# A change to a kernel

A Trainium2 kernel in raw Bass for eight cores. Each change is traced through the code before it is run; then its result is given, and at the end why.

## The inputs

From the reference program:

~~~python
kernel_name = 'mk_seq_preln_d1_jaxref_1024_cc2df4'
def setup_inputs(seed: int = 0):
    np.random.seed(seed)
    _w = jnp.asarray
    def _L0_attn_setup():
        import jax, jax.numpy as jnp
        import numpy as np
        N_EMBD = 1024
        N_HEAD = 16
        HEAD_SIZE = 64
        LN_EPS = 0.001
        key = jax.random.key(seed)
        ks = jax.random.split(key, 7)
        B, S, D, H, E = (4, 2048, N_EMBD, N_HEAD, HEAD_SIZE)
        x = jax.random.normal(ks[0], (B, S, D), dtype=jnp.float32)
        scale = 1.0 / np.sqrt(D)
        Wq = jax.random.normal(ks[1], (H, D, E), dtype=jnp.float32) * scale
        Wk = jax.random.normal(ks[2], (H, D, E), dtype=jnp.float32) * scale
        Wv = jax.random.normal(ks[3], (H, D, E), dtype=jnp.float32) * scale
        Wo = jax.random.normal(ks[4], (H * E, D), dtype=jnp.float32) * scale
        gamma = jnp.ones((D,), dtype=jnp.float32)
        beta = jnp.zeros((D,), dtype=jnp.float32)
        return {'x': x, 'Wq': Wq, 'Wk': Wk, 'Wv': Wv, 'Wo': Wo, 'gamma': gamma, 'beta': beta}
    _L0_attn_in = _L0_attn_setup()
    def _L0_ffn_setup():
        import jax, jax.numpy as jnp
        import numpy as np
        DIM = 1024
        HIDDEN = 3072
        SCALE = 1.0 / 127.0
        def _dequant(w_int, dtype):
            return w_int.astype(dtype) * jnp.asarray(SCALE, dtype)
        key = jax.random.key(seed)
        k_x, k_g, k_u, k_d = jax.random.split(key, 4)
        x = jax.random.normal(k_x, (4, 2048, DIM), dtype=jnp.float32)
        w_gate = jax.random.randint(k_g, (HIDDEN, DIM), -127, 128, dtype=jnp.int32)
        w_up = jax.random.randint(k_u, (HIDDEN, DIM), -127, 128, dtype=jnp.int32)
        w_down = jax.random.randint(k_d, (DIM, HIDDEN), -127, 128, dtype=jnp.int32)
        return {'x': x, 'w_gate': w_gate, 'w_up': w_up, 'w_down': w_down}
    _L0_ffn_in = _L0_ffn_setup()
    _d = {
        "L0_attn_x": _L0_attn_in["x"],
        "L0_attn_Wq": _L0_attn_in["Wq"],
        "L0_attn_Wk": _L0_attn_in["Wk"],
        "L0_attn_Wv": _L0_attn_in["Wv"],
        "L0_attn_Wo": _L0_attn_in["Wo"],
        "L0_attn_gamma": _L0_attn_in["gamma"],
        "L0_attn_beta": _L0_attn_in["beta"],
        "L0_ffn_w_gate": _L0_ffn_in["w_gate"],
        "L0_ffn_w_up": _L0_ffn_in["w_up"],
        "L0_ffn_w_down": _L0_ffn_in["w_down"],
    }
    _x0 = _d["L0_attn_x"]
    _d["L0_attn_x"] = jax.random.normal(jax.random.fold_in(jax.random.key(seed), 1), (16, 2048, 1024), dtype=_x0.dtype)
    del _x0
    return _d
~~~

## The kernel

This version passes the check below. Parts that the changes do not touch are left out, as marked.

~~~python
import numpy as np
import concourse.bass as bass
import concourse.mybir as mybir
from concourse.alu_op_type import AluOpType
from concourse.bass_utils import run_bass_kernel_spmd
from collections import namedtuple
from contextlib import ExitStack
F32 = mybir.dt.float32
BF16 = mybir.dt.bfloat16
I32 = mybir.dt.int32
ACT = mybir.ActivationFunctionType
AX = mybir.AxisListType
ALU = AluOpType
NCORE = 8
B_TOT = 16
SEQ = 2048
D = 1024
NHC = 24
NCH = 8
LN_EPS_PRE = 1e-5
LN_EPS_3 = 1e-3
QRING = 8
ARING = 16
NPB = 4
FILL = [(x[:-1], int(x[-1])) for x in """q4 q5 q6 q7 b0 k4 nq1 k5 b1 k6 b2 k7 b3 v4 nk1 v5 s1 v6 b4 v7 b5
t0 b6 t1 b7 t2 t3 w0 w1 q0 q1 w2 w3 q2 q3 k0 w4 w5 nq0 k1 k2 k3 w6 w7 v0 nk0 v1 v2 s0 v3""".split()]
TICKS = {"q": 8, "k": 8, "v": 8, "w": 8, "b": 1, "nq": 1, "nk": 1, "t": 4, "s": 1}
LN1_STAT = {("q", 3): (2, 0), ("k", 3): (2, 1), ("q", 5): (1, 2), ("k", 6): (1, 3)}
LN1_R = {("k", 0): (2, 0), ("w", 6): (2, 1), ("q", 6): (1, 2), ("k", 7): (1, 3)}
LN1_Z = {("w", 4): (2, 0), ("w", 7): (2, 1), ("q", 7): (1, 2), ("v", 4): (1, 3)}
LN3_A = {("q", 0): 0, ("q", 2): 1, ("nq", 0): 2, ("v", 0): 3}
LN3_R = {("q", 0): 0, ("q", 2): 1, ("nq", 0): 2, ("v", 0): 3}
LN3_X = {("q", 1): 0, ("q", 3): 1, ("k", 1): 2, ("v", 1): 3}
LN2_S0 = {("w", 2): 0, ("k", 0): 1, ("k", 2): 2, ("v", 2): 3}
LN2_S1 = {("w", 3): 0, ("w", 4): 1, ("k", 3): 2, ("s", 0): 3}
LN2_R = {("w", 3): 0, ("w", 4): 1, ("k", 3): 2, ("s", 0): 3}
LN2_Z = {("q", 2): 0, ("w", 5): 1, ("w", 6): 2, ("v", 3): 3}
TAIL = {0: "b0 b1", 1: "b2 b3 b4", 2: "b5 b6 b7", 3: "w0 w1", 6: "w2 w3", 9: "w4 w5", 12: "w6 w7"}
TAIL_DVE = {0: "b0 b1", 1: "b2 b3 b4", 2: "b5 b6 b7", 3: "w0 w1", 4: "a0", 6: "x0 w2 w3", 7: "s0 a1",
            9: "z0 x1 w4 w5", 10: "s1 a2", 12: "z1 x2 w6 w7", 13: "s2 a3", 15: "z2 x3", 16: "s3", 18: "z3"}
TAIL_ACT = {5: "f0", 8: "g0 f1", 11: "g1 f2", 14: "g2 f3", 17: "g3"}
SEMS = """d_cf d_gb d_cb d_ce d_xin d_xr0 d_xr1 d_xr2 d_x1s0 d_x1s1 d_x1s2 d_z2s d_wo d_zi0 d_zi1
d_wd0 d_wd1 d_wd2 d_xf0 d_xf1 d_xf2 d_o0 d_o1 d_o2 ex sc av mk anc sln inv fmm fed fea sq bnd st1
rln r1 zd st3 r3 xb vs vx st2 r2 z2d tmm tev gmm umm silu hm dmm oadd""".split()
Sems = namedtuple("Sems", SEMS)
# ... lines 46 to 49 left out
    def now(self, name):
        return self.get(name, 0)
def ntiles(g):
    return 4 * (g % 4) + 4
def width(g, tau):
    j = tau - 4 * (g % 4)
    return (512, 0) if j <= 0 else (512 - 128 * j, 128 * j)
def first_step(g):
    return sum(8 * ntiles(c) for c in range(g))
NSTEP = first_step(NCH)
NDUO = NSTEP // 2
TILE_OF = [(g, pr, tau) for g in range(NCH) for pr in range(8) for tau in range(ntiles(g))]
def chunk_of(g, kind, i):
    if kind in ("b", "w"):
        return g - 1
    if kind == "t":
        return g + 1
    if kind in ("q", "k", "v"):
        return g if i >= 4 else g + 1
    return g if i == 1 else g + 1
def here(g, kind, i):
    if kind == "t" and g == NCH - 1:
        return True
    return 0 <= chunk_of(g, kind, i) < NCH
def normed(g):
    return 1 <= g <= NCH
def named(text):
    return [(x[0], int(x[1:])) for x in text.split()]
def order(g):
    if g != NCH - 1:
        return FILL
    rest = [x for x in FILL if x[0] != "t"]
    at = {j: [("t", i)] for i, j in enumerate((("b", 5), ("w", 0), ("w", 2), ("w", 4)))}
    return [y for x in rest for y in [x] + at.get(x, [])]
def ticks(g, kind, i):
    return TICKS[kind] if here(g, kind, i) else min(2, TICKS[kind])
def portions(g):
    items = [(k, i, ticks(g, k, i)) for k, i in order(g)]
    if g < 0 or g >= NCH:
        return [[(k, i, 0, n) for k, i, n in items]]
    steps = [width(g, tau)[0] + 100 for _ in range(8) for tau in range(ntiles(g))]
    left, every = sum(n for _, _, n in items), sum(steps)
    out, at, pos = [], 0, 0
    for m in range(0, len(steps), 2):
        room = -(-left * (steps[m] + steps[m + 1]) // every)
        every -= steps[m] + steps[m + 1]
        duo = []
        while at < len(items) and room > 0:
            k, i, n = items[at]
            take = min(n - pos, room)
            duo.append((k, i, pos, pos + take))
            pos, room, left = pos + take, room - take, left - take
            if pos == n:
                at, pos = at + 1, 0
                if n == 1 and every > 0 and ntiles(g) > 4:
                    break
        out.append(duo)
    return out
PORTIONS = {g: portions(g) for g in range(-1, NCH + 1)}
def ended(g, m):
    return [(kind, i) for kind, i, lo, hi in PORTIONS[g][m] if hi == ticks(g, kind, i)]
def on_act(g, kind):
    return kind in ("q", "k", "v") and (g < 0 or g % 4 < 2 or (g % 4 == 2 and kind == "v"))
GROUPS = [(g, k, i) for g in range(-1, NCH + 1) for k, i in order(g) if here(g, k, i)]
GROUP_NO = {key: f + 1 for f, key in enumerate(GROUPS)}
EMPTIED = [(0, 0)]
for _g, _k, _i in GROUPS:
    _d, _a = EMPTIED[-1]
    EMPTIED.append((_d, _a + 1) if on_act(_g, _k) else (_d + 1, _a))
def kent(seq, c, p):
    if seq == 0:
        return c * 8 + p
    return ((0, 1, 8, 9, 16, 17, 24, 25), (2, 3, 4, 5, 6, 7, 10, 11),
            (12, 13, 14, 15, 18, 19, 20, 21), (22, 23, 26, 27, 28, 29, 30, 31))[c][p]
def vent(seq, t, half):
    if seq == 0:
        return half * 16 + t
    if half == 0:
        return t if t < 4 else t + 4
    return 4 + t if t < 4 else 16 + t
def seq_of(c, kind, i):
    return 16 * c + 8 * (i // 4) + (4 if kind == "k" else 0) + i % 4
def norm_no(c, kind, i):
    return 4 * c + 2 * i + (1 if kind == "nk" else 0)
NORMS = sorted(((norm_no(chunk_of(g, k, i), k, i), (g, k, i)) for g, k, i in GROUPS if k in ("nq", "nk")))
def build_program():
    nc = bass.Bass("TRN2", target_bir_lowering=False, dynamic_dma_scratch_size=8192)
    dx = nc.dram_tensor("x", [2 * SEQ, D], F32, kind="ExternalInput")
    dwq = nc.dram_tensor("wq", [8, 128, D], F32, kind="ExternalInput")
    dwk = nc.dram_tensor("wk", [8, 128, D], F32, kind="ExternalInput")
    dwv = nc.dram_tensor("wv", [8, 128, D], F32, kind="ExternalInput")
    dwo = nc.dram_tensor("wo", [8, 128, D], F32, kind="ExternalInput")
    dwg = nc.dram_tensor("wg", [NHC, 128, D], I32, kind="ExternalInput")
    dwu = nc.dram_tensor("wu", [NHC, 128, D], I32, kind="ExternalInput")
    dwd = nc.dram_tensor("wd", [NHC, 128, D], I32, kind="ExternalInput")
    dgb = nc.dram_tensor("gb", [128, 2 * D], F32, kind="ExternalInput")
    dcb = nc.dram_tensor("cb", [128, 1384], F32, kind="ExternalInput")
    dcf = nc.dram_tensor("cf", [128, 138], F32, kind="ExternalInput")
    dx1 = nc.dram_tensor("x1", [2 * SEQ, D], F32, kind="Internal")
    dz2 = nc.dram_tensor("z2", [2 * SEQ, D], BF16, kind="Internal")
    dout = nc.dram_tensor("o", [2 * SEQ, D], F32, kind="ExternalOutput")
    base = 8320
    def at(name, shape, dtype, offset):
        return nc.alloc_sbuf_tensor_at(name, shape, dtype, offset=base + offset)
# ... lines 154 to 163 left out
    bet = at("bet", [128, D], F32, 167936)
    xin = at("xin", [128, D], F32, 172032)
    zb = at("zb", [128, 4, D], BF16, 176128)
    xr = [at("xr%d" % i, [128, D], F32, 184320 + 4096 * i) for i in range(3)]
# ... lines 168 to 205 left out
    mv1 = [small[:, 18 + 2 * i:20 + 2 * i] for i in range(4)]
# ... lines 207 to 213 left out
    bns = [small[:, 82 + 12 * k:94 + 12 * k] for k in range(3)]
    def onesw(pr):
        return cb[:, 295 - pr:359 - pr]
    def esel(pr):
        return cb[:, 360 + 128 * pr:488 + 128 * pr]
    def qent(g, p):
        return (8 * g + p) % QRING
    def aent(g, p):
        return (8 * g + p) % ARING
    def xbuf(c, i):
        return (xin, xr[0], xr[1], xr[2])[i] if c == 0 else xin
    def rows(dram, c, i):
        t = 4 * c + i
        return dram[128 * t:128 * t + 128, :]
    with ExitStack() as stack:
        ent = stack.enter_context
        s01 = ent(nc.psum_tensor("s01", [128, 2, 512], F32))
        s23 = ent(nc.psum_tensor("s23", [128, 2, 512], F32))
        p4 = ent(nc.psum_tensor("p4", [128, 512], F32))
        p5 = ent(nc.psum_tensor("p5", [128, 512], F32))
        p6 = ent(nc.psum_tensor("p6", [128, 512], F32))
        p7 = ent(nc.psum_tensor("p7", [128, 512], F32))
        spair = [s01, s23]
        fbank = [p6, p7]
# ... lines 238 to 240 left out
        S = Sems(*[ent(nc.semaphore(name)) for name in SEMS])
        d_w = [ent(nc.semaphore("d_w%d" % i)) for i in range(24)]
        d_x0 = [ent(nc.semaphore("d_x0_%d" % i)) for i in range(4)]
# ... lines 244 to 269 left out
        def _(pe):
# ... lines 271 to 273 left out
            def emptied(f):
                if on_act(*GROUPS[f - 1][:2]):
                    pe.wait_ge(S.fea, EMPTIED[f][1])
                else:
                    pe.wait_ge(S.fed, EMPTIED[f][0])
            def all_emptied(f):
                pe.wait_ge(S.fed, EMPTIED[f][0])
                if EMPTIED[f][1]:
                    pe.wait_ge(S.fea, EMPTIED[f][1])
            def project(w_of, rhs_of, lo, hi, bank):
# ... lines 284 to 289 left out
                if hi == 8:
                    last.then_inc(S.fmm, 1)
            def fill(g, kind, i, lo, hi):
                if not here(g, kind, i):
                    return
                f = GROUP_NO[g, kind, i]
                if lo == 0 and f > 2:
                    emptied(f - 2)
                bank = fbank[f % 2]
                if kind in ("q", "k"):
                    w = wq if kind == "q" else wk
                    if lo == 0 and g <= 0 and chunk_of(g, kind, i) == 0:
                        pe.wait_ge(d_w[i + (8 if kind == "k" else 0)], 16)
                    if lo == 0 and (kind, i) == ("q", 0):
                        all_emptied(GROUP_NO[g, "t", 3])
# ... lines 305 to 340 left out
                elif kind == "t":
# ... lines 342 to 350 left out
                    if hi == 4:
                        last.then_inc(S.fmm, 1)
            def scores(step):
                g, pr, tau = TILE_OF[step]
                w, off = width(g, tau)
                if step == first_step(g):
                    all_emptied(GROUP_NO[g - 1, "v", 3])
                elif (pr, tau) == (4, 0):
                    all_emptied(GROUP_NO[g, "s", 1])
                if step >= 2:
                    pe.wait_ge(S.ex, step - 1)
                ke, qe, c = kent(g // 4, tau // 4, pr), qent(g, pr), 128 * (tau % 4)
                for h in range(2):
                    r = slice(64 * h, 64 * h + 64)
                    last = pe.matmul(spair[step % 2][:, h, 0:w], kb[r, ke, c:c + 128],
                                     qb[r, qe, off:off + w], start=True, stop=True,
                                     tile_position=(64 * h, 0), skip_group_check=True)
                last.then_inc(S.sc, 1)
            def values(t):
                g, pr, tau = TILE_OF[t]
                w, off = width(g, tau)
                pe.wait_ge(S.ex, t + 1)
                if tau >= 4 * (g % 4):
                    pe.wait_ge(S.mk, n("mk"))
                if (pr, tau) == (4, 4 * (g % 4)):
                    all_emptied(GROUP_NO[g, "v", 7])
                if tau == 0:
                    if t > 0:
                        pe.wait_ge(S.anc, 8 * g + pr)
                    if pr == 0 and g > 0:
                        pe.wait_ge(S.inv, g)
                end = tau == ntiles(g) - 1
                ve = vent(g // 4, tau, pr // 4)
                for h in range(2):
                    r = slice(64 * h, 64 * h + 64)
                    hc = 128 * (pr % 4) + 64 * h
                    pe.matmul(p4[r, off:off + w], vb[:, ve, hc:hc + 64], pb[t % NPB][:, h, 0:w],
                              start=(tau == 0), stop=end, tile_position=(0, 64 * h),
                              skip_group_check=True)
                for h in range(2):
                    r = slice(64 * h, 64 * h + 64)
                    last = pe.matmul(p5[r, off:off + w], onesw(pr), pb[t % NPB][:, h, 0:w],
                                     start=(pr == 0 and tau == 0), stop=(pr == 7 and end),
                                     tile_position=(0, 64 * h), skip_group_check=True)
                last.then_inc(S.av, 1)
            for kind, i, lo, hi in PORTIONS[-1][0]:
                fill(-1, kind, i, lo, hi)
            for g in range(NCH):
                for m, portion in enumerate(PORTIONS[g]):
                    step = first_step(g) + 2 * m
                    scores(step)
                    scores(step + 1)
                    if step >= 2:
                        values(step - 2)
                        values(step - 1)
                    for kind, i, lo, hi in portion:
                        fill(g, kind, i, lo, hi)
            for t in range(NSTEP - 2, NSTEP):
                values(t)
            def turn(c, i):
                pe.wait_ge(d_zi[i % 2], n("zi%d" % (i % 2), 16))
                if n("turn") > 2:
                    pe.wait_ge(S.tev, n.now("turn") - 2)
                elif n.now("turn") == 1:
                    all_emptied(len(GROUPS))
                tb = fbank[i % 2][:].bitcast(BF16)
                for dc in range(8):
                    last = pe.transpose(tb[:, 128 * dc:128 * dc + 128],
                                        zi[i % 2][:, 128 * dc:128 * dc + 128], ident)
                last.then_inc(S.tmm, 1)
# ... lines 421 to 459 left out
        def _(v):
            n = Tally()
            v.wait_ge(S.d_cf, 16)
            def norm_stats(src, parts, half):
                st = v.bn_stats(parts[:, 6 * half:6 * half + 6], src[:, 512 * half:512 * half + 512])
                if half == 1:
                    st.then_inc(S.bnd, 1)
                    n("bnd")
            def norm_sums(parts, mv, done):
                v.wait_ge(S.bnd, n.now("bnd"))
                v.bn_aggr(mv, parts).then_inc(done, 1)
            def stats1(c, i):
                t = 4 * c + i
                if c == 0:
                    v.wait_ge(d_x0[i], 16)
                else:
                    v.wait_ge(S.d_xin, 16 * (t - 3))
                if t > 0:
                    v.wait_ge(S.st1, t)
                for half in range(2):
                    norm_stats(xbuf(c, i), bns[0], half)
                norm_sums(bns[0], mv1[t % 4], S.st1)
            def z_of(c, i):
                t = 4 * c + i
                v.wait_ge(S.r1, t + 1)
                if c > 0:
                    v.wait_ge(S.fmm, GROUP_NO[c - 2, "t", i])
                v.tensor_scalar(zb[:, i, :], xbuf(c, i)[:], mv1[t % 4][:, 0:1], r1s[t % 16],
                                ALU.subtract, ALU.mult).then_inc(S.zd, 1)
            def evac(g, kind, i):
                f = GROUP_NO[g, kind, i]
                c = chunk_of(g, kind, i)
                bank = fbank[f % 2]
                v.wait_ge(S.fmm, f)
                if kind == "q":
                    v.tensor_copy(qb[:, qent(c, i), :], bank[:]).then_inc(S.fed, 1)
                elif kind == "k":
                    v.tensor_copy(kb[:, kent(c // 4, c % 4, i), :], bank[:]).then_inc(S.fed, 1)
                elif kind == "v":
                    half, t = divmod(i, 4)
# ... lines 500 to 546 left out
            def ln3_a(t):
                if t == 0:
                    v.wait_ge(S.d_gb, 32)
                v.wait_ge(S.st3, t + 1)
                v.scalar_tensor_tensor(yb[:], yb[:], mv3[t % 2][:, 0:1], gam[:], ALU.subtract,
                                       ALU.mult).then_inc(S.vx, 1)
                n("vx")
            def ln3_x(t):
                v.wait_ge(S.r3, t + 1)
                v.wait_ge(S.xb, t + 1)
                v.wait_ge(S.vx, n.now("vx"))
                v.scalar_tensor_tensor(xr[t % 3][:], yb[:], r3s[t % 2], xr[t % 3][:], ALU.mult,
                                       ALU.add).then_inc(S.vx, 1)
                n("vx")
            def ln2_s(t, half):
                if half == 0:
                    v.wait_ge(S.vx, 2 * (t + 1))
                    if t > 0:
                        v.wait_ge(S.st2, t)
                norm_stats(xr[t % 3], bns[2], half)
                if half == 1:
                    norm_sums(bns[2], mv2[t % 2], S.st2)
            def ln2_z(t):
                v.wait_ge(S.r2, t + 1)
                if t > 0:
                    v.wait_ge(S.d_z2s, 16 * t)
                v.tensor_scalar(z2b[:], xr[t % 3][:], mv2[t % 2][:, 0:1], r2s[t % 2],
                                ALU.subtract, ALU.mult).then_inc(S.z2d, 1)
            def after(g, kind, i):
                key = (kind, i)
                if here(g, kind, i) and not on_act(g, kind):
                    evac(g, kind, i)
                if normed(g):
                    if key in LN3_A:
                        ln3_a(4 * (g - 1) + LN3_A[key])
                    if key in LN3_X:
                        ln3_x(4 * (g - 1) + LN3_X[key])
                    if key in LN2_S0:
                        ln2_s(4 * (g - 1) + LN2_S0[key], 0)
                    if key in LN2_S1:
                        ln2_s(4 * (g - 1) + LN2_S1[key], 1)
                    if key in LN2_Z:
                        ln2_z(4 * (g - 1) + LN2_Z[key])
                if key in LN1_STAT:
                    d, j = LN1_STAT[key]
                    if 1 <= g + d < NCH:
                        stats1(g + d, j)
                if key in LN1_Z:
                    d, j = LN1_Z[key]
                    if 1 <= g + d < NCH:
                        z_of(g + d, j)
            stats1(0, 0)
            for i in range(1, 4):
                stats1(0, i)
                z_of(0, i - 1)
            z_of(0, 3)
            for kind, i in ended(-1, 0):
                after(-1, kind, i)
            v.wait_ge(S.d_cb, 16)
            for m in range(NDUO + 2):
                if m >= 2:
                    t = 2 * m - 3
# ... lines 609 to 621 left out
                    g = TILE_OF[2 * m][0]
                    for kind, i in ended(g, m - first_step(g) // 2):
                        after(g, kind, i)
            def tail(kind, i):
                t = 4 * (NCH - 1) + i
                if kind in ("b", "w"):
                    evac(NCH, kind, i)
                elif kind == "a":
                    ln3_a(t)
                elif kind == "x":
                    ln3_x(t)
                elif kind == "s":
                    ln2_s(t, 0)
                    ln2_s(t, 1)
                elif kind == "z":
                    ln2_z(t)
# ... lines 638 to 658 left out
        def _(a):
# ... lines 660 to 663 left out
            def rsqrt(out, var, tmp, eps, done):
                a.activation(tmp, var, ACT.Ln, bias=eps, scale=1.0).then_inc(S.rln, 1)
                a.wait_ge(S.rln, n("rln"))
                a.activation(out, tmp, ACT.Exp, scale=-0.5).then_inc(done, 1)
            def r1_of(c, i):
                t = 4 * c + i
                a.wait_ge(S.st1, t + 1)
                rsqrt(r1s[t % 16], mv1[t % 4][:, 1:2], lnt[0][t % 2], eps1, S.r1)
            def r3_of(t):
                a.wait_ge(S.st3, t + 1)
                rsqrt(r3s[t % 2], mv3[t % 2][:, 1:2], lnt[1][t % 2], eps3, S.r3)
            def r2_of(t):
                a.wait_ge(S.st2, t + 1)
                rsqrt(r2s[t % 2], mv2[t % 2][:, 1:2], lnt[2][t % 2], eps1, S.r2)
            def evac(g, kind, i):
                f = GROUP_NO[g, kind, i]
                bank = fbank[f % 2]
                a.wait_ge(S.fmm, f)
                c = chunk_of(g, kind, i)
                if kind == "q":
                    out = qb[:, qent(c, i), :]
                elif kind == "k":
                    out = kb[:, kent(c // 4, c % 4, i), :]
                else:
                    half, t = divmod(i, 4)
                    out = vb[:, vent(c // 4, 4 * (c % 4) + t, half), :]
                a.activation(out, bank[:], ACT.Copy).then_inc(S.fea, 1)
            def after(g, kind, i):
                key = (kind, i)
                if here(g, kind, i) and on_act(g, kind):
                    evac(g, kind, i)
                if normed(g) and key in LN3_R:
                    r3_of(4 * (g - 1) + LN3_R[key])
                if normed(g) and key in LN2_R:
                    r2_of(4 * (g - 1) + LN2_R[key])
                if key in LN1_R:
                    d, j = LN1_R[key]
                    if 1 <= g + d < NCH:
                        r1_of(g + d, j)
            for i in range(4):
                r1_of(0, i)
            for kind, i in ended(-1, 0):
                after(-1, kind, i)
            for m in range(NDUO + 2):
                t = 2 * m - 3
                if m >= 2 and TILE_OF[t][1:] == (7, ntiles(TILE_OF[t][0]) - 1):
                    g = TILE_OF[t][0]
# ... lines 711 to 730 left out
                    g = TILE_OF[2 * m][0]
                    for kind, i in ended(g, m - first_step(g) // 2):
                        after(g, kind, i)
            def turned(c, i):
                a.wait_ge(S.tmm, n("turn"))
                a.activation(z2t[c % 2][:, :, 128 * i:128 * i + 128],
                             fbank[i % 2][:].bitcast(BF16).rearrange("p (d t) -> p d t", d=8),
                             ACT.Copy).then_inc(S.tev, 1)
# ... lines 739 to 756 left out
        def _(g_):
# ... lines 758 to 761 left out
            for half in range(2):
# ... lines 763 to 766 left out
                for i in range(4):
                    g_.dma_start(wv[:, half, 2 * i:2 * i + 2, :].rearrange("p a b -> p (a b)"),
                                 dwv[4 * half + i, :, :]).then_inc(d_w[16 + 4 * half + i], 16)
            g_.dma_start(cb[:, 360:1384], dcb[:, 360:1384]).then_inc(S.d_ce, 16)
            for i in range(8):
                g_.dma_start(wo[:, i, :], dwo[i, :, :]).then_inc(S.d_wo, 16)
            def after(g, kind, i):
                if here(g, kind, i) and kind in ("q", "k"):
                    j = seq_of(chunk_of(g, kind, i), kind, i)
                    if j >= 4:
                        g_.wait_ge(S.fmm, GROUP_NO[NORMS[j // 4 - 1][1]])
                    f = GROUP_NO[g, kind, i]
                    if on_act(g, kind):
                        g_.wait_ge(S.fea, EMPTIED[f][1])
                    else:
                        g_.wait_ge(S.fed, EMPTIED[f][0])
                    c = chunk_of(g, kind, i)
                    src = qb[:, qent(c, i), :] if kind == "q" else kb[:, kent(c // 4, c % 4, i), :]
                    g_.tensor_tensor(sqb[:, i % 4, :], src, src, ALU.mult).then_inc(S.sq, 1)
                if normed(g) and kind == "w" and i % 2:
                    t = 4 * (g - 1) + i // 2
                    if t == 0:
                        g_.wait_ge(S.d_gb, 32)
                    g_.wait_ge(S.fed, EMPTIED[GROUP_NO[g, kind, i]][0])
                    g_.tensor_tensor(xr[t % 3][:], xr[t % 3][:], bet[:], ALU.add).then_inc(S.xb, 1)
            def ffn_weight(b):
                if b < 48:
                    src = dwu if b % 2 else dwg
                    g_.dma_start(fw[b][:], src[b // 2, :, :]).then_inc(d_w[b // 2], 16)
                else:
                    g_.dma_start(fw[b][:], dwd[b - 48, :, :]).then_inc(d_wd[(b - 48) // 8], 16)
            FREES = {("q", 7): (12, 16), ("k", 7): (16, 20), ("v", 7): (20, 28)}
            for g in range(-1, NCH):
# ... lines 800 to 827 left out
        def _(y):
# ... lines 829 to 832 left out
            def load_x(t):
                y.wait_ge(S.zd, 1 if t == 4 else t)
                if t < 4 * NCH:
                    y.dma_start(xin[:], rows(dx, 0, t)).then_inc(S.d_xin, 16)
            def load_xr(t):
                if t < 4 * NCH:
                    y.dma_start(xr[t % 3][:], rows(dx, 0, t)).then_inc(d_xr[t % 3], 16)
# ... lines 840 to 845 left out
            def load_zi(u):
                if u < 4 * NCH:
                    y.dma_start(zi[u % 2][:], rows(dz2, 0, u)).then_inc(d_zi[u % 2], 16)
            def store_x1(t):
                y.wait_ge(S.vx, 2 * (t + 1))
                y.dma_start(rows(dx1, 0, t), xr[t % 3][:]).then_inc(d_x1s[t % 3], 16)
            def store_z2(t):
                y.wait_ge(S.z2d, t + 1)
                y.dma_start(rows(dz2, 0, t), z2b[:]).then_inc(S.d_z2s, 16)
                y.wait_ge(d_x1s[t % 3], 16 * (t // 3 + 1))
                load_xr(t + 3)
            for g in range(-1, NCH):
                if g == NCH - 1:
                    y.wait_ge(S.zd, 4 * NCH)
                    y.wait_ge(S.d_z2s, 16 * 4)
                    load_zi(0)
                    load_zi(1)
                for m in range(len(PORTIONS[g])):
                    for key in ended(g, m):
                        if g == NCH - 1 and key in (("t", 0), ("t", 1)):
                            y.wait_ge(S.fmm, GROUP_NO[(g,) + key])
                            load_zi(2 + key[1])
                        if normed(g) and key in LN3_X:
                            store_x1(4 * (g - 1) + LN3_X[key])
                        if normed(g) and key in LN2_Z:
                            store_z2(4 * (g - 1) + LN2_Z[key])
                        if key in LN1_Z:
                            d, j = LN1_Z[key]
                            if 1 <= g + d < NCH:
                                load_x(4 * (g + d) + j + 1)
            def load_xf(u):
                if u < 4 * NCH:
                    y.dma_start(xr[u % 3][:], rows(dx1, 0, u)).then_inc(d_xf[u % 3], 16)
            for i in range(2, 4):
                y.wait_ge(S.fmm, GROUP_NO[NCH - 1, "t", i])
                load_zi(2 + i)
            for i in range(4):
# ... lines 883 to 899 left out
_NC_CACHE = [None]
# ... lines 901 to 912 left out
    bet = np.asarray(inputs["L0_attn_beta"], dtype=np.float32)
# ... lines 914 to 957 left out
~~~

## The check

Each version is built for the chip and then run in the instruction-level simulator with its race detector on. The run must end, and the outputs must be finite and agree with the reference within bounds. A version can fail by a data race, a semaphore race, a deadlock, NaN or inf, wrong values, a read of memory that it has not written, or a refusal by the build. The simulator fills memory that was never written with NaN and refuses most reads of bytes that still belong to an earlier tile.

## Change 1, to the kernel above

~~~diff
--- before.py
+++ after.py
@@ -22,24 +22,16 @@
 QRING = 8
 ARING = 16
 NPB = 4
+XDMA = 0
 FILL = [(x[:-1], int(x[-1])) for x in """q4 q5 q6 q7 b0 k4 nq1 k5 b1 k6 b2 k7 b3 v4 nk1 v5 s1 v6 b4 v7 b5
 t0 b6 t1 b7 t2 t3 w0 w1 q0 q1 w2 w3 q2 q3 k0 w4 w5 nq0 k1 k2 k3 w6 w7 v0 nk0 v1 v2 s0 v3""".split()]
 TICKS = {"q": 8, "k": 8, "v": 8, "w": 8, "b": 1, "nq": 1, "nk": 1, "t": 4, "s": 1}
-LN1_STAT = {("q", 3): (2, 0), ("k", 3): (2, 1), ("q", 5): (1, 2), ("k", 6): (1, 3)}
-LN1_R = {("k", 0): (2, 0), ("w", 6): (2, 1), ("q", 6): (1, 2), ("k", 7): (1, 3)}
-LN1_Z = {("w", 4): (2, 0), ("w", 7): (2, 1), ("q", 7): (1, 2), ("v", 4): (1, 3)}
-LN3_A = {("q", 0): 0, ("q", 2): 1, ("nq", 0): 2, ("v", 0): 3}
-LN3_R = {("q", 0): 0, ("q", 2): 1, ("nq", 0): 2, ("v", 0): 3}
-LN3_X = {("q", 1): 0, ("q", 3): 1, ("k", 1): 2, ("v", 1): 3}
-LN2_S0 = {("w", 2): 0, ("k", 0): 1, ("k", 2): 2, ("v", 2): 3}
-LN2_S1 = {("w", 3): 0, ("w", 4): 1, ("k", 3): 2, ("s", 0): 3}
-LN2_R = {("w", 3): 0, ("w", 4): 1, ("k", 3): 2, ("s", 0): 3}
-LN2_Z = {("q", 2): 0, ("w", 5): 1, ("w", 6): 2, ("v", 3): 3}
+PIECE = {"t": 0.7, "u": 0.9, "o": 0.8, "a": 1.35, "x": 1.3, "e": 0.7, "f": 0.9, "z": 0.8}
 TAIL = {0: "b0 b1", 1: "b2 b3 b4", 2: "b5 b6 b7", 3: "w0 w1", 6: "w2 w3", 9: "w4 w5", 12: "w6 w7"}
 TAIL_DVE = {0: "b0 b1", 1: "b2 b3 b4", 2: "b5 b6 b7", 3: "w0 w1", 4: "a0", 6: "x0 w2 w3", 7: "s0 a1",
             9: "z0 x1 w4 w5", 10: "s1 a2", 12: "z1 x2 w6 w7", 13: "s2 a3", 15: "z2 x3", 16: "s3", 18: "z3"}
 TAIL_ACT = {5: "f0", 8: "g0 f1", 11: "g1 f2", 14: "g2 f3", 17: "g3"}
-SEMS = """d_cf d_gb d_cb d_ce d_xin d_xr0 d_xr1 d_xr2 d_x1s0 d_x1s1 d_x1s2 d_z2s d_wo d_zi0 d_zi1
+SEMS = """d_cf d_gb d_cb d_ce d_xin d_xr0 d_xr1 d_xr2 d_x1s0 d_x1s1 d_x1s2 d_z2s d_xb d_wo d_zi0 d_zi1
 d_wd0 d_wd1 d_wd2 d_xf0 d_xf1 d_xf2 d_o0 d_o1 d_o2 ex sc av mk anc sln inv fmm fed fea sq bnd st1
 rln r1 zd st3 r3 xb vs vx st2 r2 z2d tmm tev gmm umm silu hm dmm oadd""".split()
 Sems = namedtuple("Sems", SEMS)
@@ -81,41 +73,165 @@
     rest = [x for x in FILL if x[0] != "t"]
     at = {j: [("t", i)] for i, j in enumerate((("b", 5), ("w", 0), ("w", 2), ("w", 4)))}
     return [y for x in rest for y in [x] + at.get(x, [])]
-def ticks(g, kind, i):
-    return TICKS[kind] if here(g, kind, i) else min(2, TICKS[kind])
-def portions(g):
-    items = [(k, i, ticks(g, k, i)) for k, i in order(g)]
-    if g < 0 or g >= NCH:
-        return [[(k, i, 0, n) for k, i, n in items]]
-    steps = [width(g, tau)[0] + 100 for _ in range(8) for tau in range(ntiles(g))]
-    left, every = sum(n for _, _, n in items), sum(steps)
-    out, at, pos = [], 0, 0
-    for m in range(0, len(steps), 2):
-        room = -(-left * (steps[m] + steps[m + 1]) // every)
-        every -= steps[m] + steps[m + 1]
-        duo = []
-        while at < len(items) and room > 0:
-            k, i, n = items[at]
-            take = min(n - pos, room)
-            duo.append((k, i, pos, pos + take))
-            pos, room, left = pos + take, room - take, left - take
-            if pos == n:
-                at, pos = at + 1, 0
-                if n == 1 and every > 0 and ntiles(g) > 4:
-                    break
-        out.append(duo)
-    return out
-PORTIONS = {g: portions(g) for g in range(-1, NCH + 1)}
+def fixed(g, m):
+    s = TILE_OF[first_step(g) + 2 * m:first_step(g) + 2 * m + 2]
+    w = sum(width(g, tau)[0] for _, _, tau in s)
+    return 3 * w / 2400 + 0.24, 2 * w / 960 + 0.1
+def rooms(g, total):
+    duos = [fixed(g, m) for m in range(4 * ntiles(g))]
+    base = [max(0.0, a - p) / 0.2133 for p, a in duos]
+    if g == NCH - 1:
+        base[-6:] = [0.0] * 6
+    if sum(base) >= total:
+        return [b * total / sum(base) for b in base]
+    return [b + (total - sum(base)) * (p + 0.5) / sum(q + 0.5 for q, _ in duos)
+            for b, (p, _) in zip(base, duos)]
+def deal():
+    out, bank, prior, ends = {}, {}, {}, []
+    held, since, at_work = [None, None], [0, 0], [None]
+    def begin(key):
+        b = min((b for b in (0, 1) if b != at_work[0]), key=lambda b: since[b])
+        bank[key], prior[key], held[b] = b, held[b], key
+        return b
+    def end(key):
+        ends.append(key)
+        since[bank[key]] = len(ends)
+    for g in range(-1, NCH + 1):
+        items = [(k, i) for k, i in order(g) if here(g, k, i)]
+        if g < 0 or g == NCH:
+            for k, i in items:
+                begin((g, k, i))
+                end((g, k, i))
+            out[g] = [[(k, i, 0, TICKS[k]) for k, i in items]]
+            continue
+        room = rooms(g, sum(TICKS[k] for k, _ in items))
+        longs, shorts, pos, todo, out[g] = [], [], 0, 0.0, []
+        for k, i in items:
+            if TICKS[k] == 1:
+                shorts.append((k, i, 0 if k == "b" else len(longs)))
+            else:
+                longs.append((k, i))
+        through = soon = 0
+        for m in range(len(room)):
+            todo = min(todo, 3.0) + room[m]
+            duo, fresh, last = [], 99, sum(room[m + 1:]) < 0.5
+            while through < len(longs) and (todo >= 0.99 or last):
+                k, i = longs[through]
+                if k == "w" and i % 2 == 0 and pos == 0 and (
+                        any(x[0] == "b" for x in shorts) if i == 0 else m < soon):
+                    other = [x for x in longs[through:] if x[0] != "w"]
+                    if not other:
+                        break
+                    longs.remove(other[0])
+                    longs.insert(through, other[0])
+                k, i = longs[through]
+                if pos == 0:
+                    at_work[0] = begin((g, k, i))
+                take = min(TICKS[k] - pos, TICKS[k] if last else int(todo + 0.01))
+                duo.append((k, i, pos, pos + take))
+                pos, todo, fresh = pos + take, todo - take, fresh + take
+                if pos == TICKS[k]:
+                    end((g, k, i))
+                    through, pos, at_work[0], fresh = through + 1, 0, None, 0
+                    if k == "w" and i % 2:
+                        soon = m + (2 if ntiles(g) == 4 or room[m] < 5 else 3)
+            for _ in range(2 if ntiles(g) == 4 or last else 1):
+                ready = [x for x in shorts if x[2] <= through and (x[0] != "b" or m >= (1 if ntiles(g) == 4 else 2))]
+                if ready and (pos == 0 or fresh >= 4 or ntiles(g) == 4 or last):
+                    x = min(ready, key=lambda x: (x[0] == "b", x[2]))
+                    shorts.remove(x)
+                    begin((g, x[0], x[1]))
+                    end((g, x[0], x[1]))
+                    duo.append((x[0], x[1], 0, 1))
+                    todo -= 1
+            out[g].append(duo)
+        assert through == len(longs) and not shorts, (g, through, shorts)
+    return out, bank, prior, ends
+PORTIONS, BANK, PRIOR, GROUPS = deal()
 def ended(g, m):
-    return [(kind, i) for kind, i, lo, hi in PORTIONS[g][m] if hi == ticks(g, kind, i)]
+    return [(kind, i) for kind, i, lo, hi in PORTIONS[g][m] if hi == TICKS[kind]]
 def on_act(g, kind):
     return kind in ("q", "k", "v") and (g < 0 or g % 4 < 2 or (g % 4 == 2 and kind == "v"))
-GROUPS = [(g, k, i) for g in range(-1, NCH + 1) for k, i in order(g) if here(g, k, i)]
 GROUP_NO = {key: f + 1 for f, key in enumerate(GROUPS)}
 EMPTIED = [(0, 0)]
 for _g, _k, _i in GROUPS:
     _d, _a = EMPTIED[-1]
     EMPTIED.append((_d, _a + 1) if on_act(_g, _k) else (_d + 1, _a))
+def plan_norms():
+    begun, over = {}, {}
+    for g in range(NCH):
+        for m, portion in enumerate(PORTIONS[g]):
+            for kind, i, lo, hi in portion:
+                begun.setdefault((g, kind, i), first_step(g) // 2 + m)
+                over[g, kind, i] = first_step(g) // 2 + m
+    pieces, roots = [[] for _ in range(NDUO)], [[] for _ in range(NDUO)]
+    firsts = list(range(5, 4 * NCH))
+    seconds = list(range(4 * (NCH - 1)))
+    stage, ready = {}, {}
+    load = 1
+    spare = 0.0
+    for duo in range(NDUO):
+        g = TILE_OF[2 * duo][0]
+        m = duo - first_step(g) // 2
+        light = ntiles(g) == 4
+        p, a = fixed(g, m)
+        p += 0.2133 * sum(hi - lo for _, _, lo, hi in PORTIONS[g][m])
+        spare = min(spare, 0.3) + max(p, a)
+        for t in (2 * duo - 2, 2 * duo - 1):
+            if t >= 0 and TILE_OF[t][2] >= 4 * (TILE_OF[t][0] % 4):
+                spare -= 0.4
+        if m % (ntiles(g) // 2) == 1 % (ntiles(g) // 2):
+            spare -= 0.7
+        for kind, i in ended(g, m):
+            if not on_act(g, kind):
+                spare -= {"w": 1.7, "nk": 1.5, "s": 0.2}.get(kind, 0.7)
+        lag = 0 if light else 1
+        moved = True
+        while moved:
+            moved = False
+            jobs = []
+            for t in seconds[:2]:
+                c, i = divmod(t, 4)
+                e = over[c + 1, "w", 2 * i + 1]
+                name = "axefz"[stage.get(("n", t), 0)]
+                when = max(ready.get(("n", t), 0), e if name == "a" else 0)
+                due = over[c + 1, "w", 2 * i + 2] - 1 if i < 3 and name in "ax" else NDUO - 3
+                if t + 3 in seconds:
+                    u, j = divmod(t + 3, 4)
+                    due = min(due, over[u + 1, "w", 2 * j] - {"a": 7, "x": 5, "e": 5, "f": 4, "z": 2}[name])
+                jobs.append((name, t, when, due))
+            if firsts:
+                t = firsts[0]
+                c, i = divmod(t, 4)
+                name = "tuo"[stage.get(("m", t), 0)]
+                when = max(ready.get(("m", t), 0), load)
+                if c >= 2:
+                    when = max(when, over[c - 2, "t", i] + (0 if name == "o" else -2))
+                jobs.append((name, t, when, begun[c - 1, "t", i] - (2 if name == "o" else 4)))
+            for name, t, when, due in sorted(jobs, key=lambda j: j[3]):
+                if when > duo or (spare < 0.6 * PIECE[name] and due > duo):
+                    continue
+                spare -= PIECE[name]
+                pieces[duo].append((name, t))
+                chain = "m" if name in "tuo" else "n"
+                stage[chain, t] = stage.get((chain, t), 0) + 1
+                if name == "a":
+                    e = min(max(over[t // 4 + 1, "w", 2 * (t % 4) + 1] + lag, duo), NDUO - 1)
+                    roots[e].append(("a", t))
+                    ready[chain, t] = e + 1
+                elif name in "uf":
+                    e = min(duo + lag, NDUO - 1)
+                    roots[e].append((name, t))
+                    ready[chain, t] = e + 1 if e < NDUO - 1 else e
+                elif name == "o":
+                    firsts.pop(0)
+                    load = duo + (1 if light else 3)
+                elif name == "z":
+                    seconds.remove(t)
+                moved = True
+                break
+    assert not firsts and not seconds, (firsts, seconds)
+    return pieces, roots
 def kent(seq, c, p):
     if seq == 0:
         return c * 8 + p
@@ -131,6 +247,7 @@
     return 16 * c + 8 * (i // 4) + (4 if kind == "k" else 0) + i % 4
 def norm_no(c, kind, i):
     return 4 * c + 2 * i + (1 if kind == "nk" else 0)
+PIECES, ROOTS = plan_norms()
 NORMS = sorted(((norm_no(chunk_of(g, k, i), k, i), (g, k, i)) for g, k, i in GROUPS if k in ("nq", "nk")))
 def build_program():
     nc = bass.Bass("TRN2", target_bir_lowering=False, dynamic_dma_scratch_size=8192)
@@ -292,10 +409,9 @@
             def fill(g, kind, i, lo, hi):
                 if not here(g, kind, i):
                     return
-                f = GROUP_NO[g, kind, i]
-                if lo == 0 and f > 2:
-                    emptied(f - 2)
-                bank = fbank[f % 2]
+                if lo == 0 and PRIOR[g, kind, i]:
+                    emptied(GROUP_NO[PRIOR[g, kind, i]])
+                bank = fbank[BANK[g, kind, i]]
                 if kind in ("q", "k"):
                     w = wq if kind == "q" else wk
                     if lo == 0 and g <= 0 and chunk_of(g, kind, i) == 0:
@@ -354,7 +470,7 @@
                 g, pr, tau = TILE_OF[step]
                 w, off = width(g, tau)
                 if step == first_step(g):
-                    all_emptied(GROUP_NO[g - 1, "v", 3])
+                    all_emptied(max(GROUP_NO[g - 1, "v", 3], GROUP_NO[g - 1, "s", 0]))
                 elif (pr, tau) == (4, 0):
                     all_emptied(GROUP_NO[g, "s", 1])
                 if step >= 2:
@@ -373,7 +489,7 @@
                 if tau >= 4 * (g % 4):
                     pe.wait_ge(S.mk, n("mk"))
                 if (pr, tau) == (4, 4 * (g % 4)):
-                    all_emptied(GROUP_NO[g, "v", 7])
+                    all_emptied(max(GROUP_NO[g, "v", 7], GROUP_NO[g, "k", 7]))
                 if tau == 0:
                     if t > 0:
                         pe.wait_ge(S.anc, 8 * g + pr)
@@ -400,11 +516,11 @@
                     step = first_step(g) + 2 * m
                     scores(step)
                     scores(step + 1)
+                    for kind, i, lo, hi in portion:
+                        fill(g, kind, i, lo, hi)
                     if step >= 2:
                         values(step - 2)
                         values(step - 1)
-                    for kind, i, lo, hi in portion:
-                        fill(g, kind, i, lo, hi)
             for t in range(NSTEP - 2, NSTEP):
                 values(t)
             def turn(c, i):
@@ -468,17 +584,18 @@
             def norm_sums(parts, mv, done):
                 v.wait_ge(S.bnd, n.now("bnd"))
                 v.bn_aggr(mv, parts).then_inc(done, 1)
-            def stats1(c, i):
+            def stats1(c, i, half):
                 t = 4 * c + i
-                if c == 0:
-                    v.wait_ge(d_x0[i], 16)
-                else:
-                    v.wait_ge(S.d_xin, 16 * (t - 3))
-                if t > 0:
-                    v.wait_ge(S.st1, t)
-                for half in range(2):
-                    norm_stats(xbuf(c, i), bns[0], half)
-                norm_sums(bns[0], mv1[t % 4], S.st1)
+                if half == 0:
+                    if c == 0:
+                        v.wait_ge(d_x0[i], 16)
+                    else:
+                        v.wait_ge(S.d_xin, 16 * (t - 3))
+                    if t > 0:
+                        v.wait_ge(S.st1, t)
+                norm_stats(xbuf(c, i), bns[0], half)
+                if half == 1:
+                    norm_sums(bns[0], mv1[t % 4], S.st1)
             def z_of(c, i):
                 t = 4 * c + i
                 v.wait_ge(S.r1, t + 1)
@@ -489,7 +606,7 @@
             def evac(g, kind, i):
                 f = GROUP_NO[g, kind, i]
                 c = chunk_of(g, kind, i)
-                bank = fbank[f % 2]
+                bank = fbank[BANK[g, kind, i]]
                 v.wait_ge(S.fmm, f)
                 if kind == "q":
                     v.tensor_copy(qb[:, qent(c, i), :], bank[:]).then_inc(S.fed, 1)
@@ -553,7 +670,10 @@
                 n("vx")
             def ln3_x(t):
                 v.wait_ge(S.r3, t + 1)
-                v.wait_ge(S.xb, t + 1)
+                if t < XDMA:
+                    v.wait_ge(S.d_xb, 16 * (t + 1))
+                else:
+                    v.wait_ge(S.xb, t + 1 - XDMA)
                 v.wait_ge(S.vx, n.now("vx"))
                 v.scalar_tensor_tensor(xr[t % 3][:], yb[:], r3s[t % 2], xr[t % 3][:], ALU.mult,
                                        ALU.add).then_inc(S.vx, 1)
@@ -573,35 +693,35 @@
                 v.tensor_scalar(z2b[:], xr[t % 3][:], mv2[t % 2][:, 0:1], r2s[t % 2],
                                 ALU.subtract, ALU.mult).then_inc(S.z2d, 1)
             def after(g, kind, i):
-                key = (kind, i)
-                if here(g, kind, i) and not on_act(g, kind):
+                if not on_act(g, kind):
                     evac(g, kind, i)
-                if normed(g):
-                    if key in LN3_A:
-                        ln3_a(4 * (g - 1) + LN3_A[key])
-                    if key in LN3_X:
-                        ln3_x(4 * (g - 1) + LN3_X[key])
-                    if key in LN2_S0:
-                        ln2_s(4 * (g - 1) + LN2_S0[key], 0)
-                    if key in LN2_S1:
-                        ln2_s(4 * (g - 1) + LN2_S1[key], 1)
-                    if key in LN2_Z:
-                        ln2_z(4 * (g - 1) + LN2_Z[key])
-                if key in LN1_STAT:
-                    d, j = LN1_STAT[key]
-                    if 1 <= g + d < NCH:
-                        stats1(g + d, j)
-                if key in LN1_Z:
-                    d, j = LN1_Z[key]
-                    if 1 <= g + d < NCH:
-                        z_of(g + d, j)
-            stats1(0, 0)
-            for i in range(1, 4):
-                stats1(0, i)
-                z_of(0, i - 1)
+            def piece(name, t):
+                c, i = divmod(t, 4)
+                if name in ("t", "u"):
+                    stats1(c, i, 0 if name == "t" else 1)
+                elif name == "o":
+                    z_of(c, i)
+                elif name == "a":
+                    ln3_a(t)
+                elif name == "x":
+                    ln3_x(t)
+                elif name in ("e", "f"):
+                    ln2_s(t, 0 if name == "e" else 1)
+                elif name == "z":
+                    ln2_z(t)
+            for i in range(4):
+                stats1(0, i, 0)
+                stats1(0, i, 1)
+                if i > 0:
+                    z_of(0, i - 1)
             z_of(0, 3)
             for kind, i in ended(-1, 0):
                 after(-1, kind, i)
+                if (kind, i) == ("v", 0):
+                    stats1(1, 0, 0)
+                    stats1(1, 0, 1)
+                elif (kind, i) == ("v", 2):
+                    z_of(1, 0)
             v.wait_ge(S.d_cb, 16)
             for m in range(NDUO + 2):
                 if m >= 2:
@@ -622,6 +742,8 @@
                     g = TILE_OF[2 * m][0]
                     for kind, i in ended(g, m - first_step(g) // 2):
                         after(g, kind, i)
+                    for name, t in PIECES[m]:
+                        piece(name, t)
             def tail(kind, i):
                 t = 4 * (NCH - 1) + i
                 if kind in ("b", "w"):
@@ -677,7 +799,7 @@
                 rsqrt(r2s[t % 2], mv2[t % 2][:, 1:2], lnt[2][t % 2], eps1, S.r2)
             def evac(g, kind, i):
                 f = GROUP_NO[g, kind, i]
-                bank = fbank[f % 2]
+                bank = fbank[BANK[g, kind, i]]
                 a.wait_ge(S.fmm, f)
                 c = chunk_of(g, kind, i)
                 if kind == "q":
@@ -689,21 +811,21 @@
                     out = vb[:, vent(c // 4, 4 * (c % 4) + t, half), :]
                 a.activation(out, bank[:], ACT.Copy).then_inc(S.fea, 1)
             def after(g, kind, i):
-                key = (kind, i)
-                if here(g, kind, i) and on_act(g, kind):
+                if on_act(g, kind):
                     evac(g, kind, i)
-                if normed(g) and key in LN3_R:
-                    r3_of(4 * (g - 1) + LN3_R[key])
-                if normed(g) and key in LN2_R:
-                    r2_of(4 * (g - 1) + LN2_R[key])
-                if key in LN1_R:
-                    d, j = LN1_R[key]
-                    if 1 <= g + d < NCH:
-                        r1_of(g + d, j)
+            def root(name, t):
+                if name == "a":
+                    r3_of(t)
+                elif name == "f":
+                    r2_of(t)
+                else:
+                    r1_of(t // 4, t % 4)
             for i in range(4):
                 r1_of(0, i)
             for kind, i in ended(-1, 0):
                 after(-1, kind, i)
+                if (kind, i) == ("v", 1):
+                    r1_of(1, 0)
             for m in range(NDUO + 2):
                 t = 2 * m - 3
                 if m >= 2 and TILE_OF[t][1:] == (7, ntiles(TILE_OF[t][0]) - 1):
@@ -731,6 +853,8 @@
                     g = TILE_OF[2 * m][0]
                     for kind, i in ended(g, m - first_step(g) // 2):
                         after(g, kind, i)
+                    for name, t in ROOTS[m]:
+                        root(name, t)
             def turned(c, i):
                 a.wait_ge(S.tmm, n("turn"))
                 a.activation(z2t[c % 2][:, :, 128 * i:128 * i + 128],
@@ -771,7 +895,7 @@
             for i in range(8):
                 g_.dma_start(wo[:, i, :], dwo[i, :, :]).then_inc(S.d_wo, 16)
             def after(g, kind, i):
-                if here(g, kind, i) and kind in ("q", "k"):
+                if kind in ("q", "k"):
                     j = seq_of(chunk_of(g, kind, i), kind, i)
                     if j >= 4:
                         g_.wait_ge(S.fmm, GROUP_NO[NORMS[j // 4 - 1][1]])
@@ -783,12 +907,15 @@
                     c = chunk_of(g, kind, i)
                     src = qb[:, qent(c, i), :] if kind == "q" else kb[:, kent(c // 4, c % 4, i), :]
                     g_.tensor_tensor(sqb[:, i % 4, :], src, src, ALU.mult).then_inc(S.sq, 1)
-                if normed(g) and kind == "w" and i % 2:
+                if kind == "w" and i % 2:
                     t = 4 * (g - 1) + i // 2
                     if t == 0:
                         g_.wait_ge(S.d_gb, 32)
                     g_.wait_ge(S.fed, EMPTIED[GROUP_NO[g, kind, i]][0])
-                    g_.tensor_tensor(xr[t % 3][:], xr[t % 3][:], bet[:], ALU.add).then_inc(S.xb, 1)
+                    if t < XDMA:
+                        g_.dma_start(xr[t % 3][:], bet[:], accum_op=ALU.add).then_inc(S.d_xb, 16)
+                    else:
+                        g_.tensor_tensor(xr[t % 3][:], xr[t % 3][:], bet[:], ALU.add).then_inc(S.xb, 1)
             def ffn_weight(b):
                 if b < 48:
                     src = dwu if b % 2 else dwg
@@ -854,7 +981,8 @@
                 y.dma_start(rows(dz2, 0, t), z2b[:]).then_inc(S.d_z2s, 16)
                 y.wait_ge(d_x1s[t % 3], 16 * (t // 3 + 1))
                 load_xr(t + 3)
-            for g in range(-1, NCH):
+            load_x(5)
+            for g in range(NCH):
                 if g == NCH - 1:
                     y.wait_ge(S.zd, 4 * NCH)
                     y.wait_ge(S.d_z2s, 16 * 4)
@@ -865,14 +993,13 @@
                         if g == NCH - 1 and key in (("t", 0), ("t", 1)):
                             y.wait_ge(S.fmm, GROUP_NO[(g,) + key])
                             load_zi(2 + key[1])
-                        if normed(g) and key in LN3_X:
-                            store_x1(4 * (g - 1) + LN3_X[key])
-                        if normed(g) and key in LN2_Z:
-                            store_z2(4 * (g - 1) + LN2_Z[key])
-                        if key in LN1_Z:
-                            d, j = LN1_Z[key]
-                            if 1 <= g + d < NCH:
-                                load_x(4 * (g + d) + j + 1)
+                    for name, t in PIECES[first_step(g) // 2 + m]:
+                        if name == "x":
+                            store_x1(t)
+                        elif name == "z":
+                            store_z2(t)
+                        elif name == "o":
+                            load_x(t + 1)
             def load_xf(u):
                 if u < 4 * NCH:
                     y.dma_start(xr[u % 3][:], rows(dx1, 0, u)).then_inc(d_xf[u % 3], 16)
~~~

### Trace

1. The diff, in order:
 - The fixed LN1/LN2/LN3 tables go. `PIECE`, `XDMA = 0` and the semaphore `d_xb` come in.
 - `portions` becomes `deal()`, which yields `PORTIONS`, `BANK`, `PRIOR` and `GROUPS` (banks p6/p7).
 - `plan_norms()` yields `PIECES` (DVE, sync) and `ROOTS` (ACT).
 - PE: `fill` uses `BANK`/`PRIOR`, two `all_emptied` waits take a max, and fills move ahead of `values`.
 - DVE: `stats1` is split by half, pieces run after evacuations, and t=4 is handled in the prologue.
 - ACT: roots run after evacuations. GPSIMD: an `accum_op` branch under `t < XDMA`. Sync: `load_x(5)` and piece-driven stores.
 - Bodies of `fill`, `evac` for w/t, `kernel` and `project` are partly left out, so their inner waits are not judged.

2. Banks. `begin` picks the least recently ended bank other than `at_work[0]` and records `prior[key] = held[b]`. First trips at g=-1: the first group takes bank 0 with prior None, and `end` sets since[0]=1. The second takes bank 1, the third bank 0 with prior = the first. A short dealt in the middle of a long takes the other bank, since `at_work` excludes the long's. PE waits `emptied(GROUP_NO[PRIOR[...]])` at lo == 0, and both evacuators read `fbank[BANK[g, kind, i]]`. PE and its reader therefore meet in one bank only through `fmm` and `fed`/`fea`.

3. Numbering. `S.fmm` rises when a group's last matmul issues, and GROUPS is now appended at `end`. A short dealt inside a long therefore gets the smaller number, as on PE. TensorE matmuls complete in program order by the Trainium skill's TensorE page, so `wait_ge(S.fmm, f)` names the right group. `EMPTIED` follows the same list, and DVE and ACT evacuate through `ended(g, m)`, in that order.

4. Can the moved `fill` block PE before `values` that the fill needs? At local m, PE issues scores(2m), fills, then values(2m-2). A `b` needs the previous chunk's final value step, issued at m=0. DVE and ACT treat t = 2m-3 at iteration m, so that step reaches them at m=1. `b` is dealt at m ≥ 1 for four tiles and m ≥ 2 otherwise. Evacuations of duo m stand after the t = 2m-3 work in those loops. Values needed by that work were issued in iteration m-1. No cycle follows.

5. Are the groups that scores and values wait for dealt early enough? Step (4,0) needs `s1`, at duo 2*ntiles.
 - g=7: longs are 12·8 + 8·8 + 4·4 = 176, plus 11 shorts = 187. The base rooms are about 23.7 per head pair, 190 less 17 for the zeroed last six. The remainder is spread, giving about 102 ticks by duo 32. `s1` needs v5: 80 + 11 = 91. It fits. v7 needs 107 by duo 39, where about 125 are available.
 - g=4: total 286 over 16 duos, rooms about 22.2 and 13.5 alternately. Duo 8 has about 143 behind it, against 91; v7 must fall by duo 9.
 The next chunk's scores wait for the max of v3 and s0, both dealt in g. The max is needed because `s0` now may fall on either side of v3; it covers q, k and both norms.

6. Norm order: GPSIMD reuses `sqb[:, i % 4, :]` after `g_.wait_ge(S.fmm, GROUP_NO[NORMS[j // 4 - 1][1]])`. Shorts are taken by smallest threshold, with non-b first, so nq, nk, s keep their order. GPSIMD may stand at k4 until nq1 is issued, but PE does not need k4's square to issue nq1. That wait ends.

7. LN1. t=4: DVE runs `stats1(1, 0, …)` after ("v",0), ACT `r1_of(1, 0)` after ("v",1), DVE `z_of(1, 0)` after ("v",2). xin for t=4 is the load in lines left out; `load_x` itself waits zd ≥ 1. z_of waits r1 ≥ 5 and the fmm of (-1,"t",0), so zb[:,0] has been read. Then zd=5 releases `load_x(5)`, and `firsts` starts at 5. Later `o` for t loads t+1; the last, t=31, stops at `t < 4 * NCH`.

8. Might a `t` fill be reached before its `o` piece? At g=0, t=5 runs t,u at duo 1 or so, its root in the same duo (lag 0), `o` next, and about two duos per tile. The PE `t` fills begin near duo 7, after 96 ticks of longs. The due is `begun - 2`, and a due job ignores `spare`. For c=5 the earliest is over[3,"t",i], around a third into 64 duos, needed in g=4. Ample room.

9. Root waits: `o` waits r1, `x` waits r3, `z` waits r2. Each is ready at e+1, after ACT's root at e. ACT's root waits DVE pieces (for r3, the evacuation of w(2i+1)) at or before e, and evacuations precede both. At e = NDUO-1, `z` shares the duo with `f`, but ACT waits only for `f`. No circle.

10. The sharp place is yb: `x` must read it before the evacuation of w(2i+2) overwrites it on DVE. The due date covers `x` only if `a` is early, since the root comes between. Could `a` slip?
 - g=4, by hand: w0 and w1 end near m=7. The extra due `over[u+1,"w",2j] - 7` is about 14-7 = 7, so `a` is forced at 7 and x goes at 8. w2 ends at about 10.
 - w2, w3 end near 10: an even duo with 6.3 in hand, less .8, 3.4 and .7, leaves 1.4 ≥ .81. `a` runs at 10, x is due at 11, w4 is gated by `soon` = 12.
 - Heavy chunks: lag 1, next w begins at m+2 with 8 ticks over two duos, or m+3. With `a` at m or m+1, x comes at m+2, before m+3. `a` at m+2 would need `spare` low at m and at m+1; a typical m+1 holds about 2.6 less 1.4. Tight, and not proved for all chunks.

11. xr ring: z(t) precedes `load_xr(t+3)`, which waits d_x1s. Dues of 7, 5, 5, 4 and 2 duos before w of t+3 keep `z` ahead of the evacuation needing the load. Sync takes pieces in DVE's order, so it follows DVE.

12. bns[0]: `stats1` half 0 waits `st1 ≥ t`, and halves t,u run in order as one chain. `bnd` is tallied at half 1 only; e/f use bns[2]. The aggregate waits a count that includes its own increment.

13. XDMA = 0 makes the `d_xb` branches dead, and `S.xb` keeps t+1. `PIECES` sits after `norm_no` but uses only `deal` results, `fixed` and `on_act`, all defined. `here` filters items, so `after` without `here` has no missing key.

14. Forecast: the riskiest new access is `x` reading yb and xr on the planned duo. The `soon` gate with the forced due closes it in g=4, and with slack elsewhere. The remaining doubt is a late `a` in an uncomputed chunk (wrong values or a hang), or an assert in the planners. A pass is most likely.

Verdict before the run: it passes the check (chance of passing: 72 in 100).

### Result

The version passed the check. It also gave the right result on a Trainium2 chip.

## Why change 1 passed

A near version deadlocked:

~~~text
DeadlockException: Deadlock detected!
simulate(): machine quiescent with 5 timeline(s) still parked — deadlock:
  Core 0: PE waits for DVE, DVE waits for PE.
  Core 0: PE is stuck at I-985 (EventSemaphore, just before kernel.py:456): zd (Sem140) is 7 and must be >= 8. DVE I-16719 (TensorScalarPtr, kernel.py:595) would add 1, but comes 16 instructions after I-16703, where DVE is stuck; 24 more instructions would add to it.
  Core 0: DVE is stuck at I-16703 (EventSemaphore, just before kernel.py:612): fmm (Sem132) is 37 and must be >= 38. PE I-993 (Matmult, kernel.py:456) would add 1, but comes 8 instructions after I-985, where PE is stuck; 366 more instructions would add to it.
[cut]
~~~

From that version to this one:

~~~diff
--- before.py
+++ after.py
@@ -112,11 +112,15 @@
             else:
                 longs.append((k, i))
-        through = 0
+        through = soon = 0
         for m in range(len(room)):
             todo = min(todo, 3.0) + room[m]
             duo, fresh, last = [], 99, sum(room[m + 1:]) < 0.5
             while through < len(longs) and (todo >= 0.99 or last):
-                if longs[through] == ("w", 0) and pos == 0 and any(x[0] == "b" for x in shorts):
+                k, i = longs[through]
+                if k == "w" and i % 2 == 0 and pos == 0 and (
+                        any(x[0] == "b" for x in shorts) if i == 0 else m < soon):
                     other = [x for x in longs[through:] if x[0] != "w"]
+                    if not other:
+                        break
                     longs.remove(other[0])
                     longs.insert(through, other[0])
@@ -130,4 +134,6 @@
                     end((g, k, i))
                     through, pos, at_work[0], fresh = through + 1, 0, None, 0
+                    if k == "w" and i % 2:
+                        soon = m + (2 if ntiles(g) == 4 or room[m] < 5 else 3)
             for _ in range(2 if ntiles(g) == 4 or last else 1):
                 ready = [x for x in shorts if x[2] <= through and (x[0] != "b" or m >= (1 if ntiles(g) == 4 else 2))]
@@ -191,4 +197,7 @@
                 when = max(ready.get(("n", t), 0), e if name == "a" else 0)
                 due = over[c + 1, "w", 2 * i + 2] - 1 if i < 3 and name in "ax" else NDUO - 3
+                if t + 3 in seconds:
+                    u, j = divmod(t + 3, 4)
+                    due = min(due, over[u + 1, "w", 2 * j] - {"a": 7, "x": 5, "e": 5, "f": 4, "z": 2}[name])
                 jobs.append((name, t, when, due))
             if firsts:
@@ -217,5 +226,5 @@
                 elif name == "o":
                     firsts.pop(0)
-                    load = duo + (2 if light else 3)
+                    load = duo + (1 if light else 3)
                 elif name == "z":
                     seconds.remove(t)
~~~

The place most easily broken is the LN1 chain of chunk 1. Its `t` fills sit in g=0, and on DVE `evac` stands before the pieces of a duo. Each `o` must therefore be planned in an earlier duo than its `t` group; the code decides this.

In g=0 the items total 214 ticks and rooms alternate at about 16.8 and 10.0. By hand, t0 and t1 fall in duo 7, t2 and t3 in duo 8. With `load = duo + (1 if light else 3)`, tiles 5, 6, 7 run `t`,`u` in duos 1, 3, 5 and `o` in 2, 4, 6.

The near version's 2 gives `t`,`u` in 1, 4, 8 and `o` in 2, 6, 9; the charge for nk1 in duo 5 leaves too little `spare` for tile 6's `o` there. The due cannot help, because `when > duo` skips a job even when overdue.

Group 38 is ("t", 3) of g=0: 19 groups in g=-1, 15 more, then four `t`. So in duo 8 DVE waits `fmm` ≥ 38 ahead of `z_of` for t=7, while PE waits `zd` ≥ 8 ahead of that group's transposes. The message shows exactly this pair, with `zd` at 7 and `fmm` at 37.

The trace in hindsight. The forecast was right. Step 8 decided it: about two duos per tile against `t` fills near duo 7. It did not carry the chain to tile 7 (`o` in duo 6, t3 in duo 8).

Step 3, "rises when a group's last matmul issues", is false: the Trainium skill's PSUM page has an engine-attached increment fire on completion. Step 13, "uses only `deal` results, `fixed` and `on_act`", is false: `plan_norms` also reads `PIECE`, `TILE_OF`, `first_step`, `ntiles` and `NDUO`, all defined earlier.

Step 10's "`a` is forced at 7 and x goes at 8" is false too: dealt by hand, w1 of g=4 ends in duo 8, so `when` keeps `a` out of duo 7 and x out of duo 8. The .7 it takes off in duo 10 is not charged there, since that duo is even and only w2 and w3 are evacuated by DVE. Its conclusion stands, because w2 ends in duo 10 and x is due at 9.

Step 7 leaned on left-out lines for the load of t=4, and step 10 on the left-out w `evac`. The plan is static, so the pass settles step 10's late `a` and step 14's asserts for this kernel.

To carry over. When a static planner places a producer on an in-order engine behind waits for the consumer's output, compute the duo of the last tile in the shortest chunk, and check that deadlines are not overruled by an earliest-start gate.
